# A change to a kernel

A Trainium2 kernel in raw Bass. Each change is traced through the code before it is run; then its result is given, and at the end why.

## The inputs

From the reference program:

~~~python
kernel_name = 'mk_adj_resnorm_d1_adj_r2_8797a3'
_drawn_inputs = setup_inputs
def setup_inputs(seed: int=0):
    np.random.seed(seed)
    _w = jnp.asarray
    def _rec_inputs():
        import jax
        import jax.numpy as jnp
        _gk = jax.random.key(seed)
        x = -0.0002928 + 1 * jax.random.normal(jax.random.fold_in(_gk, 1), (8, 1024, 128), jnp.float32)
        _w = (1.0 + jnp.arange(1024, dtype=jnp.float32)) ** (-0.5)
        _w = _w / _w.mean()
        _pij = jnp.clip(0.0078125 * _w[:, None] * _w[None, :], 0.0, 1.0)
        _a = jax.random.uniform(jax.random.fold_in(_gk, 2), (8, 1024, 1024)) < _pij
        _af = _a.astype(jnp.float32)
        adj = _af
        _nm = jnp.ones((8, 1024), dtype=bool)
        nodemask = jnp.where(_nm, 1.0, 0.0).astype(jnp.float32)
        return (x, adj, nodemask)
    x, adj, nodemask = _rec_inputs()
    def _L0_gnn_setup():
        import jax, jax.numpy as jnp
        import numpy as np
        B, N, C, L = (32, 512, 128, 4)
        def _gru_cell(m, h, w_ih, w_hh, b_ih, b_hh):
            gx = m @ w_ih.T + b_ih
            gh = h @ w_hh.T + b_hh
            xr, xz, xn = jnp.split(gx, 3, axis=-1)
            hr, hz, hn = jnp.split(gh, 3, axis=-1)
            r = jax.nn.sigmoid(xr + hr)
            z = jax.nn.sigmoid(xz + hz)
            n = jnp.tanh(xn + r * hn)
            return (1.0 - z) * n + z * h
        key = jax.random.key(seed)
        ks = jax.random.split(key, 8)
        x = jax.random.normal(ks[0], (B, N, C), dtype=jnp.float32)
        adj = jax.random.randint(ks[1], (B, N, N), 0, 2).astype(jnp.float32)
        mask = jnp.ones((B, N), dtype=jnp.float32)
        s = 1.0 / np.sqrt(C)
        weight = jax.random.uniform(ks[2], (L, C, C), minval=-s, maxval=s, dtype=jnp.float32)
        w_ih = jax.random.uniform(ks[3], (L, 3 * C, C), minval=-s, maxval=s, dtype=jnp.float32)
        w_hh = jax.random.uniform(ks[4], (L, 3 * C, C), minval=-s, maxval=s, dtype=jnp.float32)
        b_ih = jax.random.uniform(ks[5], (L, 3 * C), minval=-s, maxval=s, dtype=jnp.float32)
        b_hh = jax.random.uniform(ks[6], (L, 3 * C), minval=-s, maxval=s, dtype=jnp.float32)
        return {'x': x, 'adj': adj, 'mask': mask, 'weight': weight, 'w_ih': w_ih, 'w_hh': w_hh, 'b_ih': b_ih, 'b_hh': b_hh}
    _L0_gnn_all = _L0_gnn_setup()
    _L0_gnn_in = {k: v for k, v in _L0_gnn_all.items() if k in ('weight', 'w_ih', 'w_hh', 'b_ih', 'b_hh')}
    del _L0_gnn_all
    return {'x': x, 'adj': adj, 'nodemask': nodemask, 'L0_gnn_weight': _L0_gnn_in['weight'], 'L0_gnn_w_ih': _L0_gnn_in['w_ih'], 'L0_gnn_w_hh': _L0_gnn_in['w_hh'], 'L0_gnn_b_ih': _L0_gnn_in['b_ih'], 'L0_gnn_b_hh': _L0_gnn_in['b_hh']}
def setup_inputs(seed=0):
    import zlib
    import numpy as np
    out = dict(_drawn_inputs(seed))
    spreads = {}
    factors = {}
    for name, (base, spread) in spreads.items():
        noise = np.random.default_rng([zlib.crc32(name.encode()), seed]).standard_normal(out[name].shape)
        drawn = base * np.exp(spread * noise) if base else spread * noise
        out[name] = jnp.asarray(drawn.astype(out[name].dtype))
    for name, factor in factors.items():
        out[name] = (out[name] * factor).astype(out[name].dtype)
    return out
~~~

## The kernel

This version passes the check below. Parts that the changes do not touch are left out, as marked.

~~~python
from contextlib import ExitStack
import concourse.bass as bass
from concourse import mybir
F32 = mybir.dt.float32
F32R = mybir.dt.float32r
I32 = mybir.dt.int32
U16 = mybir.dt.uint16
BF16 = mybir.dt.bfloat16
ALU = mybir.AluOpType
ACT = mybir.ActivationFunctionType
AX = mybir.AxisListType
P = 128
EPS = 1e-5
def gnn_kernel(nc, x, adj, nodemask, weight, w_ih, w_hh, b_ih, b_hh, out):
    B, N, C = x.shape
    L = weight.shape[0]
    NB = N // P
    H = N // 2
    HB = NB // 2
    G = 3
    PAIRS = B // 2
    STEPS = 2 * L
    HS = 2 * STEPS
    HS_IN = HS - 4
    LOWBITS = 0xFFF
    ctx = ExitStack()
    with ctx:
        def sb(name, shape, dt=F32):
            return ctx.enter_context(nc.sbuf_tensor(name, shape, dt))
        def sem(name):
            return ctx.enter_context(nc.semaphore(name))
# ... lines 32 to 51 left out
        bias = sb("bias", [P, 2, L * G])
# ... lines 53 to 60 left out
        mv = sb("mv", [P, 2, NB, 2])
        vare = sb("vare", [P, 2, NB])
        mhalf = sb("mhalf", [P, NB])
        rstd = sb("rstd", [P, 2, NB])
        shift = sb("shift", [P, NB])
        p_S = [ctx.enter_context(nc.psum_tensor(f"p_S{h}", [P, H], F32)) for h in range(2)]
        p_r = ctx.enter_context(nc.psum_tensor("p_r", [P, H], F32))
        p_z = ctx.enter_context(nc.psum_tensor("p_z", [P, H], F32))
        p_hn = ctx.enter_context(nc.psum_tensor("p_hn", [P, H], F32))
        p_xn = ctx.enter_context(nc.psum_tensor("p_xn", [P, H], F32))
        p_tr = [ctx.enter_context(nc.psum_tensor(f"p_tr{h}", [P, HB, P], F32)) for h in range(2)]
        p_start = [(p_r, p_z), (p_S[0], p_S[1]), (p_hn, p_xn), (p_r, p_z)]
        p_rows = p_start[L - 1][1][:, G * C:]
        Q = P // 32
        bounce = nc.dram_tensor("bounce", [2, P, H], F32, kind="Internal").ap()
        turned = work[:, 0]
        back = low[:, :].bitcast(F32).rearrange("p (h q j c) -> p h q j c", h=2, q=Q, j=HB)
        def natural(t, s, h):
            return t[:, s, h * HB:(h + 1) * HB].rearrange("p j (q c) -> p q j c", q=Q)
        def flat(t):
            return t[:, :, :].rearrange("p a b -> p (a b)")
# ... lines 82 to 140 left out
        rstd_made = sem("rstd_made")
        y_normed = sem("y_normed")
        shift_made = sem("shift_made")
# ... lines 144 to 168 left out
        CHAIN = 5
# ... lines 170 to 173 left out
        def pairs(eng, body):
            body(0, True, False)
            with eng.Fori(1, PAIRS - 1) as p:
                body(p, False, False)
            body(PAIRS - 1, False, True)
        def general(eng, body, stores=False):
            eng.wait_ge(flag_made, 1)
            inexact = eng.value_load(flag[0:1, 0:1], min_val=0, max_val=1)
            if stores:
                eng.wait_ge(out_stored[0], 16 * PAIRS)
                eng.wait_ge(out_stored[1], 16 * (PAIRS + 2))
            with eng.If(inexact != 0):
                with eng.Fori(0, B) as b:
                    body(b)
                if stores:
                    eng.wait_ge(out_stored[1], 16 * (PAIRS + 2 + B))
        def half(h):
            return slice(h * H, (h + 1) * H)
        def quarter(n):
            return slice(n * H // 2, (n + 1) * H // 2)
        LAST_BLOCKS = (slice(0, HB), slice(HB, HB + HB // 2), slice(HB + HB // 2, NB))
        def wait_adj(eng, graph, j, graph1=False):
            if graph1:
                if j % 2:
                    eng.wait_ge(adj1_ready, j // 2 + 1)
                else:
                    eng.wait_ge(adj_ready, NB + j + 2)
            else:
                eng.wait_ge(adj_ready, NB * graph + j + 1)
        def store_last(eng, n):
            eng.wait_ge(y_normed, B - 1 + n)
            eng.dma_start(out_v[B - 1][:, LAST_BLOCKS[n]], y[:, 1, LAST_BLOCKS[n]]).then_inc(out_stored[1], 16)
        block = ctx.enter_context(nc.Block())
        @block.sync
        def _(sp):
            def load_layer(l):
                sp.dma_start(w_nat[l][:, 0], weight[l]).then_inc(w_in[l], 16)
                sp.dma_start(w_nat[l][:, 1:1 + G], w_ih[l].rearrange("(q p) d -> p q d", p=P)).then_inc(w_in[l], 16)
                sp.dma_start(w_nat[l][:, 1 + G:], w_hh[l].rearrange("(q p) d -> p q d", p=P)).then_inc(w_in[l], 16)
# ... lines 213 to 225 left out
            def next_adj(p, s, first, blocks):
                for j in blocks:
                    sp.wait_ge(adj_checked, NB * (2 * p + 1 + s) + j + 1)
                    wait_adj(sp, 2 * p + 1 + s, j, first and s == 0)
                    sp.dma_start(adj_in[:, j], adj_v[2 * p + 2 + s, j]).then_inc(adj_loaded[j], 16)
            def store(p, s):
                sp.wait_ge(y_normed, 2 * p + s + 1)
                sp.dma_start(out_v[2 * p + s], y[:, s]).then_inc(out_stored[s], 16)
            def load_y(p, s, first):
                if not first:
                    sp.wait_ge(out_stored[s], 16 * p)
                sp.dma_start(y[:, s], x_v[2 * p + s]).then_inc(y_loaded[s], 16)
# ... lines 238 to 255 left out
            def body(p, first, last):
                for g in range(STEPS):
# ... lines 258 to 261 left out
                    if g in (2, 3):
                        if not last:
                            next_adj(p, 0, first, range((g - 2) * HB, (g - 1) * HB))
                        if g == 3 and not first:
                            store(p - 1, 0)
                    elif g == 4:
                        if first:
                            sp.wait_ge(start_tr, L)
                        load_y(p, 0, first)
                    elif g == 5:
                        if not first:
                            store(p - 1, 1)
                    elif g == STEPS - 2:
                        load_y(p, 1, first)
                    if last:
                        pass
# ... lines 278 to 291 left out
            def graph(b):
                sp.dma_start(adj_in[:, :, :], adj_v[b].rearrange("j p n -> p j n")).then_inc(g_loaded, 16)
                sp.dma_start(x_in[:, 0], x_v[b]).then_inc(g_loaded, 16)
                sp.wait_ge(out_stored[1], 16 * (PAIRS + 2) + 16 * b)
                sp.dma_start(y[:, 0], x_v[b]).then_inc(g_loaded, 16)
                sp.wait_ge(g_normed, b + 1)
                sp.dma_start(out_v[b], y[:, 0]).then_inc(out_stored[1], 16)
# ... lines 299 to 319 left out
            def join_weights(l):
                pe.wait_ge(start_copied, l + 1)
                nc.tensor.matmul(p_start[l][0][:, 0:G * C], w_tr[:, l, G * C:], w_tr[:, l, 0:G * C],
                                 start=True, stop=True).then_inc(start_joined, 1)
            def transpose_x(p, s, first):
                pe.wait_ge(x_loaded[s], 16 * (p + 1))
                for h in range(2):
                    if not (first and s == 0):
                        pe.wait_ge(xT_done, 4 * p + 2 * s - 2 + h + 1)
                    for i in range(HB):
                        last = nc.tensor.transpose(p_tr[h][:, i, :], x_in[:, s, h * HB + i], ident[:, :])
                    last.then_inc(x_tr, 1)
# ... lines 332 to 341 left out
            def transpose_h(p, g, h):
                pe.wait_ge(h_new, HS * p + 2 * g + h + 1)
                for i in range(HB):
                    n0 = h * H + i * P
                    last = nc.tensor.transpose(p_tr[h][:, i, :], hT[:, g % 2, n0:n0 + P], ident[:, :])
                last.then_inc(h_tr, 1)
# ... lines 348 to 379 left out
            def product_high(bank, w, l, q, v, start):
                w_h, w_l = w
                cols = slice(q * C, (q + 1) * C)
                nc.tensor.matmul(bank[:, :], w_h[:, l, cols], v[0], start=start, stop=False)
                nc.tensor.matmul(bank[:, :], w_l[:, l, cols], v[0], start=False, stop=False)
            def product_low(bank, w, l, q, v, stop):
                return nc.tensor.matmul(bank[:, :], w[0][:, l, q * C:(q + 1) * C], v[1], start=False, stop=stop)
            def product(bank, w, l, q, v, start, stop):
                product_high(bank, w, l, q, v, start)
                return product_low(bank, w, l, q, v, stop)
# ... lines 390 to 423 left out
            def low_total():
                pe.wait_ge(low_red, 1)
                nc.tensor.matmul(p_S[0][0:1, 0:1], lowf[:, 0:1], ones[:, 0:1], start=True, stop=True).then_inc(low_sum, 1)
            def transpose_last(p, n):
                pe.wait_ge(h_new, HS * p + 2 * STEPS + n)
                bank = (p_tr[1], p_S[0][:, :].rearrange("p (i c) -> p i c", c=C))[n]
                for i in range(HB // 2):
                    n0 = H + quarter(n).start + i * P
                    last = nc.tensor.transpose(bank[:, i, :], hT[:, 1, n0:n0 + P], ident[:, :])
                last.then_inc(h_tr, 1)
            def last_step(p):
                g = STEPS - 1
                pe.wait_ge(flag_made, 1)
                for n in range(2):
                    aggregate_part(p, g, 0, n)
                gates(p, g, 0, False)
                for n in range(2):
                    aggregate_part(p, g, 1, n)
                gates(p, g, 1, False, lambda: transpose_h(p, g, 0))
                for n in range(2):
                    transpose_last(p, n)
# ... lines 445 to 498 left out
        def _(act):
            def copy(dst, src):
                return nc.scalar.activation(dst, src, ACT.Copy)
# ... lines 502 to 504 left out
            def split_w_hh(l):
                act.wait_ge(start_tr, l + 1)
                if l == L - 1:
                    act.wait_ge(rows_out, 1)
                copy(wh_hi[:, l], p_start[l][1][:, 0:G * C])
            def split_joined(l):
                act.wait_ge(start_joined, l + 1)
                copy(wx_hi[:, l], p_start[l][0][:, 0:G * C]).then_inc(start_hi, 1)
            def take_adj(p, s, j, first=False):
                act.wait_ge(adj_loaded[j], 16 * (2 * p + s + 1))
                copy(adj_hi[:, s, j], adj_in[:, j]).then_inc(adj_ready, 2 if first and s == 1 else 1)
            def check_adj(p, s, j):
                act.wait_ge(adj_loaded[j], 16 * (2 * p + s + 1))
                act.wait_ge(adj_checked, NB * (2 * p + s) + j)
                nc.scalar.activation(low_words[:, :], adj_in[:, j].bitcast(U16)[:, ::2], ACT.Copy,
                                     accum_out=low_sums[:, bass.ds(NB * (2 * p + s) + j, 1)]).then_inc(adj_checked, 1)
            def split_x(p, s, first):
                act.wait_ge(x_loaded[s], 16 * (p + 1))
                if not first:
                    act.wait_ge(s_done, HS * (p - 1) + 2 * (STEPS - 2 + s) + 2)
                copy(nat_hi[:, s], x_in[:, s]).then_inc(xnat_hi, 1)
            def take_xT(p, s):
                for h in range(2):
                    act.wait_ge(x_tr, 4 * p + 2 * s + h + 1)
                    copy(hT_hi[:, s, half(h)], flat(p_tr[h])).then_inc(xT_hi, 1)
            def take_back(p, g, h):
                act.wait_ge(bounce_back[h], 16 * (STEPS * p + g + 1))
                copy(natural(nat_hi, g % 2, h), back[:, h]).then_inc(nat_hi_made, 1)
            def free_turned(p, g, h, first):
                if not (first and g == 0):
                    act.wait_ge(bounce_out[h], 16 * (STEPS * p + g))
            def gate(dst, bank, done, made, func, b, p, k):
                act.wait_ge(done, HS * p + k + 1)
                nc.scalar.activation(dst, bank, func, bias=b).then_inc(made, 1)
            def s_high(p, g, h):
                act.wait_ge(s_done, HS * p + 2 * g + h + 1)
                copy(S_hi[:, h], p_S[h][:, :]).then_inc(s_hi_made, 1)
            def h_high(p, g, h):
                act.wait_ge(h_new, HS * p + 2 * g + h + 1)
                copy(hT_hi[:, g % 2, half(h)], hT[:, g % 2, half(h)]).then_inc(h_hi_made, 1)
            def normalise_former(blocks):
                for j in blocks:
                    last = nc.scalar.activation(y[:, 0, j], y[:, 0, j], ACT.Identity, bias=shift[:, j:j + 1],
                                                scale=rstd[:, 0, j:j + 1])
                if blocks.stop == NB:
                    last.then_inc(y0_normed, 1)
            def last_step(p):
                g, l = STEPS - 1, L - 1
                k = 2 * g
                b_r, b_z = bsum[:, G * l:G * l + 1], bsum[:, G * l + 1:G * l + 2]
                b_n = bias[:, 0, G * l + 2:G * l + 3]
                s_high(p, g, 0)
                free_turned(p, g, 0, False)
                gate(r_sb[:, 0], p_r[:, :], r_done, r_act, ACT.Sigmoid, b_r, p, k)
                gate(z_sb[:, 0], p_z[:, :], z_done, z_act, ACT.Sigmoid, b_z, p, k)
                gate(n_sb[:, 0], t_sb[:, 0], t_add, n_act, ACT.Tanh, b_n, p, k)
                s_high(p, g, 1)
                k += 1
                act.wait_ge(shift_made, 1)
                normalise_former(range(0, NB // 4))
                free_turned(p, g, 1, False)
                act.wait_ge(r_done, HS * p + k + 1)
                for n in range(2):
                    nc.scalar.activation(r_sb[:, 1, quarter(n)], p_r[:, quarter(n)], ACT.Sigmoid,
                                         bias=b_r).then_inc(r_act, 1)
                gate(z_sb[:, 1], p_z[:, :], z_done, z_act, ACT.Sigmoid, b_z, p, k)
                for n in range(2):
                    act.wait_ge(t_add, HS * p + k + 1 + n)
                    nc.scalar.activation(n_sb[:, 1, quarter(n)], t_sb[:, 1, quarter(n)], ACT.Tanh,
                                         bias=b_n).then_inc(n_act, 1)
            def body(p, first, last):
                checks = [(p, 1, j) for j in range(NB)] + [(p + 1, 0, j) for j in range(NB) if not last]
                for g in range(STEPS):
# ... lines 578 to 581 left out
                    places = ((),) * 4
                    if g == 0:
                        graph_of = (p, 1)
                        places = ((), (0,), (2, 4), (6,)) if first else ((), (4, 5), (6, 7), ())
                    elif g == STEPS - 2 and not last:
                        graph_of = (p + 1, 0)
                        places = ((), (0,), (1,), (2, 3, 4, 5))
                    elif g == STEPS - 1 and not last:
                        graph_of = (p + 1, 0)
                        places = ((6,), (7,), (), ())
                    def fill(n):
                        for j in places[n]:
                            take_adj(*graph_of, j, first and g == 0)
                        if g and checks:
                            check_adj(*checks.pop(0))
                    if l == 0 and not (first and g == 0):
                        take_xT(p, s)
                    s_high(p, g, 0)
                    if 1 <= g <= STEPS - 2:
                        h_high(p, g - 1, 1)
                    if g == 0:
                        split_x(p, 1, first)
                    elif g == STEPS - 1 and not last:
                        split_x(p + 1, 0, False)
                    fill(0)
                    s_high(p, g, 1)
                    if 1 <= g <= STEPS - 2:
                        take_back(p, g - 1, 0)
                    fill(1)
                    for h in range(2):
                        k = 2 * g + h
                        free_turned(p, g, h, first)
                        gate(r_sb[:, h], p_r[:, :], r_done, r_act, ACT.Sigmoid, bsum[:, G * l:G * l + 1], p, k)
                        gate(z_sb[:, h], p_z[:, :], z_done, z_act, ACT.Sigmoid, bsum[:, G * l + 1:G * l + 2], p, k)
                        if h == 0 and 1 <= g <= STEPS - 2:
                            take_back(p, g - 1, 1)
                        gate(n_sb[:, h], t_sb[:, h], t_add, n_act, ACT.Tanh, bias[:, 0, G * l + 2:G * l + 3], p, k)
                        if h == 0:
                            fill(2)
                            if g == STEPS - 1 and not last:
                                take_adj(p + 1, 1, 0)
                    if l < L - 1:
                        h_high(p, g, 0)
                    fill(3)
                    if g == STEPS - 1 and not last:
                        for j in range(1, 4):
                            take_adj(p + 1, 1, j)
            split_w_hh(0)
            split_w_hh(1)
# ... lines 631 to 638 left out
            for j in range(1, NB):
                if j == NB - 2:
                    take_xT(0, 0)
                take_adj(0, 0, j)
            act.wait_ge(rows_out, 2)
            pairs(act, body)
            normalise_former(range(NB // 4, NB))
            store_last(act, 1)
            def graph(b):
                for h in range(2):
                    act.wait_ge(g_xtr, 2 * b + h + 1)
                    copy(hT[:, 0, half(h)], flat(p_tr[h])).then_inc(g_xT, 1)
                for l in range(L):
                    for h in range(2):
                        act.wait_ge(g_s, 2 * L * b + 2 * l + h + 1)
                        copy(g_S[:, half(h)], p_S[h][:, :]).then_inc(g_s_out, 1)
                    for h in range(2):
# ... lines 656 to 665 left out
        def _(dve):
            def lo(dst, src, hi):
                return nc.vector.tensor_tensor(dst, src, hi.bitcast(F32), ALU.subtract)
# ... lines 669 to 672 left out
            def copy_weights(l):
                dve.wait_ge(start_tr, l + 1)
                nc.vector.tensor_copy(w_tr[:, l], p_start[l][0][:, 0:(1 + G) * C]).then_inc(start_copied, 1)
            def split_weights(l):
                dve.wait_ge(start_hi, l + 1)
                lo(wh_lo[:, l], p_start[l][1][:, 0:G * C], wh_hi[:, l])
                lo(wx_lo[:, l], p_start[l][0][:, 0:G * C], wx_hi[:, l]).then_inc(start_lo, 1)
            def split_x(p, s):
                dve.wait_ge(xnat_hi, 2 * p + s + 1)
                lo(nat_lo[:, s], x_in[:, s], nat_hi[:, s]).then_inc(xnat_lo, 1)
# ... lines 683 to 692 left out
            dve.wait_ge(rows_out, 1)
            nc.vector.tensor_tensor(bsum[:, :], bias[:, 0], bias[:, 1], ALU.add).then_inc(rows_out, 1)
            def check_adj(p, s, j, first=False):
                dve.wait_ge(adj_loaded[j], 16 * (2 * p + s + 1))
                if not (first and s == 0 and j == 0):
                    dve.wait_ge(adj_checked, NB * (2 * p + s) + j)
                nc.vector.tensor_tensor(low[:, :], low[:, :], adj_in[:, j].bitcast(I32),
                                        ALU.bitwise_or).then_inc(adj_checked, 1)
            def take_xT(p, s):
                for h in range(2):
                    dve.wait_ge(xT_hi, 4 * p + 2 * s + h + 1)
                    lo(hT_lo[:, s, half(h)], flat(p_tr[h]), hT_hi[:, s, half(h)]).then_inc(xT_done, 1)
            def take_adj1(j):
                dve.wait_ge(adj_loaded[j], 32)
                nc.vector.tensor_copy(adj_hi[:, 1, j], adj_in[:, j]).then_inc(adj1_ready, 1)
            def turn(p, g, h):
                dve.wait_ge(h_new, HS * p + 2 * g + h + 1)
                nc.vector.transpose(turned[:, h].rearrange("p (m j c) -> p m j c", m=Q, j=HB),
                                    hT[:, g % 2, half(h)].rearrange("p (j r m) -> p m j r", j=HB, m=Q)).then_inc(h_turned, 1)
            def take_back(p, g, h):
                dve.wait_ge(nat_hi_made, HS_IN * p + 2 * g + h + 1)
                lo(natural(nat_lo, g % 2, h), back[:, h], natural(nat_hi, g % 2, h)).then_inc(nat_split, 1)
            def residual(p, s, h, measured=True):
                if h == 0:
                    dve.wait_ge(y_loaded[s], 16 * (p + 1))
                dve.wait_ge(bounce_back[h], 16 * (STEPS * p + STEPS - 2 + s + 1))
                for i in range(HB):
                    j = h * HB + i
                    col = NB * (2 * p + s) + j
                    after = y[:, s, j].rearrange("p (q c) -> p q c", q=Q)
                    last = nc.vector.scalar_tensor_tensor(after, back[:, h, :, i], mask[:, bass.ds(col, 1)], after,
                                                          ALU.mult, ALU.add)
                last.then_inc(y_added, 1)
                if measured:
                    measure(p, s, h)
            def measure(p, s, h):
                dve.wait_ge(y_added, 4 * p + 2 * s + h + 1)
                for i in range(HB):
                    j = h * HB + i
                    last = nc.vector.bn_stats(stats[:, j], y[:, s, j])
                last.then_inc(y_stats, 1)
            def wait_stats(p, s, h):
                dve.wait_ge(y_stats, 4 * p + 2 * s + h + 1)
            def moments(s, h):
                for j in range(h * HB, (h + 1) * HB):
                    last = nc.vector.bn_aggr(mv[:, s, j], stats[:, j])
                if h == 1:
                    last.then_inc(y_aggr, 1)
            def variance_eps(p, s):
                dve.wait_ge(y_aggr, 2 * p + s + 1)
                nc.vector.tensor_scalar(vare[:, s], mv[:, s, :, 1], EPS, None, ALU.add).then_inc(var_eps, 1)
            def normalise(p, s, blocks):
                dve.wait_ge(rstd_made, 2 * p + s + 1)
                for j in blocks:
                    last = nc.vector.tensor_scalar(y[:, s, j], y[:, s, j], mv[:, s, j, 0:1], rstd[:, s, j:j + 1],
                                                   ALU.subtract, ALU.mult)
                if blocks.stop == NB:
                    last.then_inc(y_normed, 1)
            def s_low(p, g, h):
                dve.wait_ge(s_hi_made, HS * p + 2 * g + h + 1)
                lo(S_lo[:, h], p_S[h][:, :], S_hi[:, h]).then_inc(s_split, 1)
            def new_state(p, g, h):
                dve.wait_ge(d_mul, HS * p + 2 * g + h + 1)
                nc.vector.tensor_tensor(hT[:, g % 2, half(h)], n_sb[:, h], t_sb[:, h], ALU.add).then_inc(h_new, 1)
            def h_low(p, g, h):
                dve.wait_ge(h_hi_made, HS_IN * p + 2 * g + h + 1)
                lo(hT_lo[:, g % 2, half(h)], hT[:, g % 2, half(h)], hT_hi[:, g % 2, half(h)]).then_inc(h_split, 1)
            def mask_first():
                dve.wait_ge(adj_checked, NB)
                nc.vector.tensor_scalar(low[:, :], low[:, :], LOWBITS, None, ALU.bitwise_and).then_inc(low_masked, 1)
                dve.wait_ge(low_masked, 1)
                nc.vector.tensor_reduce(low_sums[:, 0:1], low[:, :], AX.X, ALU.max).then_inc(low_first, 1)
            def mask_low():
                dve.wait_ge(adj_checked, B * NB)
                dve.wait_ge(low_first, 1)
                nc.vector.tensor_reduce(lowf[:, :], low_sums[:, :], AX.X, ALU.max).then_inc(low_red, 1)
            def gated(p, k, h, cols, n=0):
                dve.wait_ge(hn_done, HS * p + k + 1)
                dve.wait_ge(r_act, HS * p + k + 1 + n)
                nc.vector.scalar_tensor_tensor(t_sb[:, h, cols], p_hn[:, cols], bias[:, 1, G * L - 1:G * L],
                                               r_sb[:, h, cols], ALU.add, ALU.mult).then_inc(t_mul, 1)
            def candidate(p, k, h, cols, n=0):
                dve.wait_ge(xn_done, HS * p + k + 1)
                dve.wait_ge(t_mul, HS * p + k + 1 + n)
                nc.vector.tensor_tensor(t_sb[:, h, cols], p_xn[:, cols], t_sb[:, h, cols], ALU.add).then_inc(t_add, 1)
            def last_normalise(n):
                dve.wait_ge(rstd_made, B + n)
                for j in range(LAST_BLOCKS[n].start, LAST_BLOCKS[n].stop):
                    last = nc.vector.tensor_scalar(y[:, 1, j], y[:, 1, j], mv[:, 1, j, 0:1], rstd[:, 1, j:j + 1],
                                                   ALU.subtract, ALU.mult)
                last.then_inc(y_normed, 1)
            def last_variance(p, n):
                blocks = LAST_BLOCKS[n]
                dve.wait_ge(y_stats, 4 * p + 2 + n + 1)
                for j in range(blocks.start, blocks.stop):
                    last = nc.vector.bn_aggr(mv[:, 1, j], stats[:, j])
                last.then_inc(y_aggr, 1)
                dve.wait_ge(y_aggr, 2 * p + 1 + n + 1)
                nc.vector.tensor_scalar(vare[:, 1, blocks], mv[:, 1, blocks, 1], EPS, None, ALU.add).then_inc(var_eps, 1)
            def last_half_residual(p):
                dve.wait_ge(y_loaded[1], 16 * (p + 1))
                dve.wait_ge(h_tr, 1)
                for j in range(HB):
                    last = nc.vector.scalar_tensor_tensor(y[:, 1, j], p_tr[0][:, j, :], mask[:, (B - 1) * NB + j:(B - 1) * NB + j + 1],
                                                          y[:, 1, j], ALU.mult, ALU.add)
                last.then_inc(y_added, 1)
            def last_residual(p, n):
                bank = (p_tr[1], p_S[0][:, :].rearrange("p (i c) -> p i c", c=C))[n]
                dve.wait_ge(h_tr, 2 + n)
                for i in range(HB // 2):
                    j = LAST_BLOCKS[1 + n].start + i
                    last = nc.vector.scalar_tensor_tensor(y[:, 1, j], bank[:, i, :], mask[:, (B - 1) * NB + j:(B - 1) * NB + j + 1],
                                                          y[:, 1, j], ALU.mult, ALU.add)
                last.then_inc(y_added, 1)
            def last_measure(p, n):
                dve.wait_ge(y_added, 4 * p + 3 + n + 1)
                for j in range(LAST_BLOCKS[1 + n].start, LAST_BLOCKS[1 + n].stop):
                    last = nc.vector.bn_stats(stats[:, j], y[:, 1, j])
                last.then_inc(y_stats, 1)
            def last_step(p):
                g = STEPS - 1
                k = 2 * g
                whole = slice(0, H)
                s_low(p, g, 0)
                new_state(p, g - 1, 1)
                turn(p, g - 1, 1)
                residual(p, 0, 0)
                gated(p, k, 0, whole)
                candidate(p, k, 0, whole)
                wait_stats(p, 0, 0)
                moments(0, 0)
                s_low(p, g, 1)
                new_state(p, g, 0)
                residual(p, 0, 1)
                wait_stats(p, 0, 1)
                moments(0, 1)
                variance_eps(p, 0)
                dve.wait_ge(rstd_made, B - 1)
                nc.vector.scalar_tensor_tensor(shift[:, :], mv[:, 0, :, 0], -1.0, rstd[:, 0], ALU.mult,
                                               ALU.mult).then_inc(shift_made, 1)
                last_half_residual(p)
                k += 1
                for n in range(2):
                    gated(p, k, 1, quarter(n), n)
                for n in range(2):
                    candidate(p, k, 1, quarter(n), n)
                dve.wait_ge(z_act, HS * p + k + 1)
                nc.vector.tensor_scalar(r_sb[:, 1], z_sb[:, 1], -1.0, 1.0, ALU.mult, ALU.add).then_inc(z_rest, 1)
                measure(p, 1, 0)
                dve.wait_ge(z_rest, 1)
                for n in range(2):
                    dve.wait_ge(n_act, HS * p + k + 1 + n)
                    nc.vector.tensor_tensor(n_sb[:, 1, quarter(n)], r_sb[:, 1, quarter(n)], n_sb[:, 1, quarter(n)],
                                            ALU.mult).then_inc(n_kept, 1)
                for n in range(2):
                    dve.wait_ge(n_kept, n + 1)
                    dve.wait_ge(h_kept, n + 1)
                    cols = slice(H + quarter(n).start, H + quarter(n).stop)
                    nc.vector.tensor_tensor(hT[:, 1, cols], n_sb[:, 1, quarter(n)], t_sb[:, 0, quarter(n)],
                                            ALU.add).then_inc(h_new, 1)
                last_variance(p, 0)
                last_residual(p, 0)
                last_measure(p, 0)
                last_variance(p, 1)
                last_residual(p, 1)
                last_measure(p, 1)
                last_variance(p, 2)
                for n in range(3):
                    last_normalise(n)
            def body(p, first, last):
                checks = [(0, 0, NB - 2), (0, 0, NB - 1)] if first else []
                def fill():
                    if checks:
                        check_adj(*checks.pop(0))
                        if not checks:
                            mask_first()
                def part_of(g, n):
                    i = 2 * ((g - 1) % 2) + n
                    return range(i * (NB // 4), (i + 1) * (NB // 4))
                for g in range(STEPS):
                    l, s = divmod(g, 2)
                    if last and g == STEPS - 1:
# ... lines 875 to 893 left out
                        split_x(p + 1, 0)
                    fill()
                    s_low(p, g, 1)
                    for h in range(2):
                        k = 2 * g + h
                        if h == 0:
                            if ended:
                                residual(*ended, 0)
                                wait_stats(*ended, 0)
                            elif g:
                                take_back(p, g - 1, 0)
                        dve.wait_ge(hn_done, HS * p + k + 1)
                        dve.wait_ge(r_act, HS * p + k + 1)
                        nc.vector.scalar_tensor_tensor(t_sb[:, h], p_hn[:, :], bias[:, 1, G * l + 2:G * l + 3],
                                                       r_sb[:, h], ALU.add, ALU.mult).then_inc(t_mul, 1)
                        if ended:
                            moments(ended[1], h)
                        dve.wait_ge(xn_done, HS * p + k + 1)
                        dve.wait_ge(t_mul, HS * p + k + 1)
                        nc.vector.tensor_tensor(t_sb[:, h], p_xn[:, :], t_sb[:, h], ALU.add).then_inc(t_add, 1)
                        if h == 0:
                            if ended:
                                residual(*ended, 1)
                                wait_stats(*ended, 1)
                            elif g:
                                take_back(p, g - 1, 1)
                            if 1 <= g <= 4 and not first:
                                normalise(p - 1, (g - 1) // 2, part_of(g, 0))
                            if last and g == STEPS - 2:
                                dve.wait_ge(low_sum, 1)
                                nc.vector.tensor_scalar(flag[0:1, :], p_S[0][0:1, 0:1], 0.0, None,
# ... lines 925 to 927 left out
                                take_adj1(1)
                    if first and g == 0:
                        take_adj1(3)
                    if ended:
                        variance_eps(*ended)
                    new_state(p, g, 0)
                    turn(p, g, 0)
                    if l < L - 1:
                        h_low(p, g, 0)
                    if first and g == 0:
                        take_adj1(5)
                    if 1 <= g <= 4 and not first:
                        normalise(p - 1, (g - 1) // 2, part_of(g, 1))
                    fill()
                    if last and g == STEPS // 2:
                        mask_low()
# ... lines 944 to 947 left out
            def graph(b):
                for l in range(L):
                    for h in range(2):
# ... lines 951 to 953 left out
                        nc.vector.scalar_tensor_tensor(t, p_hn[:, :], bias[:, 1, G * l + 2:G * l + 3],
                                                       r_sb[:, 0], ALU.add, ALU.mult).then_inc(g_dve, 1)
                        dve.wait_ge(g_dve, CHAIN * m + 1)
                        nc.vector.tensor_tensor(t, p_xn[:, :], t, ALU.add).then_inc(g_dve, 1)
                        dve.wait_ge(g_n, m + 1)
                        nc.vector.tensor_tensor(t, hT[:, 0, half(h)], n, ALU.subtract).then_inc(g_dve, 1)
                        dve.wait_ge(g_dve, CHAIN * m + 3)
                        nc.vector.tensor_tensor(t, z, t, ALU.mult).then_inc(g_dve, 1)
                        dve.wait_ge(g_dve, CHAIN * m + 4)
                        nc.vector.tensor_tensor(hT[:, 0, half(h)], n, t, ALU.add).then_inc(g_dve, 1)
# ... lines 964 to 992 left out
        def _(pool):
# ... lines 994 to 997 left out
            nc.gpsimd.memset(mhalf[:, :], -0.5)
            def inverse_deviation(p, s):
                pool.wait_ge(var_eps, 2 * p + s + 1)
                nc.gpsimd.tensor_tensor(rstd[:, s], vare[:, s], mhalf[:, :], ALU.pow).then_inc(rstd_made, 1)
            def body(p, first, last):
                for g in range(STEPS):
# ... lines 1004 to 1009 left out
                    for h in range(1 if last and g == STEPS - 1 else 2):
# ... lines 1011 to 1014 left out
                        nc.gpsimd.tensor_tensor(t_sb[:, h], hT[:, s, half(h)], n_sb[:, h],
                                                ALU.subtract).then_inc(d_sub, 1)
                        pool.wait_ge(d_sub, HS * p + k + 1)
                        nc.gpsimd.tensor_tensor(t_sb[:, h], z_sb[:, h], t_sb[:, h],
                                                ALU.mult).then_inc(d_mul, 1)
                    if g == 0 and not first:
                        inverse_deviation(p - 1, 1)
                    elif g == STEPS - 1:
                        inverse_deviation(p, 0)
            pairs(pool, body)
            pool.wait_ge(z_act, HS * PAIRS)
            pool.wait_ge(h_new, HS * PAIRS - 1)
            for n in range(2):
                cols = slice(H + quarter(n).start, H + quarter(n).stop)
                nc.gpsimd.tensor_tensor(t_sb[:, 0, quarter(n)], z_sb[:, 1, quarter(n)], hT[:, 1, cols],
                                        ALU.mult).then_inc(h_kept, 1)
            for n, blocks in enumerate(LAST_BLOCKS):
                pool.wait_ge(var_eps, B + n)
                nc.gpsimd.tensor_tensor(rstd[:, 1, blocks], vare[:, 1, blocks],
                                        mhalf[:, 0:blocks.stop - blocks.start], ALU.pow).then_inc(rstd_made, 1)
            def graph(b):
                pool.wait_ge(g_var, b + 1)
                nc.gpsimd.tensor_tensor(rstd[:, 0], vare[:, 0], mhalf[:, :], ALU.pow).then_inc(g_rstd, 1)
            general(pool, graph)
_INS = ['x', 'adj', 'nodemask', 'L0_gnn_weight', 'L0_gnn_w_ih', 'L0_gnn_w_hh', 'L0_gnn_b_ih', 'L0_gnn_b_hh']
def kernel(**inputs):
# ... lines 1041 to 1046 left out
    for name in _INS:
        a = _np.ascontiguousarray(inputs[name])
        arrays[f"in_{name}_dram"] = a
        args.append(nc.dram_tensor(f"in_{name}_dram", a.shape, _mybir.dt.from_np(a.dtype), kind="ExternalInput").ap())
    out = nc.dram_tensor("out_0_dram", inputs["x"].shape, _mybir.dt.float32, kind="ExternalOutput").ap()
# ... lines 1052 to 1055 left out
~~~

## The check

Each version is built for the chip and then run in the instruction-level simulator with its race detector on. The run must end, and the outputs must be finite and agree with the reference within bounds. A version can fail by a data race, a semaphore race, a deadlock, NaN or inf, wrong values, a read of memory that it has not written, or a refusal by the build. The simulator fills memory that was never written with NaN and refuses most reads of bytes that still belong to an earlier tile. The race detector takes semaphore waits and drains, with what follows from them, as order. Queue order serves between TensorE's matmuls and transposes, except in the row-tile case below; on another engine it does not order a compute instruction's write after an earlier compute instruction's read, whatever the distance. It also counts as data races, when nothing orders them, two engines on one PSUM bank and 32-partition quadrant, reads included; two matmuls from different row tiles of one tiling mode into one bank and quadrant; and two Pool instructions in which different Q7 cores both read or both write the same 16 partitions, the cores being counted from each operand's start partition. A wait on an engine's compute instruction covers its earlier compute instructions. Most reads of SBUF or PSUM bytes last written under another tensor's name are refused, padding included.

## Change 1, to the kernel above

~~~diff
--- before.py
+++ after.py
@@ -62,7 +62,7 @@
         vare = sb("vare", [P, 2, NB])
         mhalf = sb("mhalf", [P, NB])
         rstd = sb("rstd", [P, 2, NB])
-        shift = sb("shift", [P, NB])
+        shift = sb("shift", [P, 2, NB])
         p_S = [ctx.enter_context(nc.psum_tensor(f"p_S{h}", [P, H], F32)) for h in range(2)]
         p_r = ctx.enter_context(nc.psum_tensor("p_r", [P, H], F32))
         p_z = ctx.enter_context(nc.psum_tensor("p_z", [P, H], F32))
@@ -262,15 +262,15 @@
                     if g in (2, 3):
                         if not last:
                             next_adj(p, 0, first, range((g - 2) * HB, (g - 1) * HB))
-                        if g == 3 and not first:
-                            store(p - 1, 0)
                     elif g == 4:
                         if first:
                             sp.wait_ge(start_tr, L)
-                        load_y(p, 0, first)
+                        else:
+                            store(p - 1, 0)
                     elif g == 5:
                         if not first:
                             store(p - 1, 1)
+                        load_y(p, 0, first)
                     elif g == STEPS - 2:
                         load_y(p, 1, first)
                     if last:
@@ -542,10 +542,18 @@
             def h_high(p, g, h):
                 act.wait_ge(h_new, HS * p + 2 * g + h + 1)
                 copy(hT_hi[:, g % 2, half(h)], hT[:, g % 2, half(h)]).then_inc(h_hi_made, 1)
+            def scale_blocks(s, blocks):
+                for j in blocks:
+                    last = nc.scalar.activation(y[:, s, j], y[:, s, j], ACT.Identity, bias=shift[:, s, j:j + 1],
+                                                scale=rstd[:, s, j:j + 1])
+                return last
+            def normalise(p, s, blocks):
+                act.wait_ge(shift_made, 2 * p + s + 1)
+                last = scale_blocks(s, blocks)
+                if blocks.stop == NB:
+                    last.then_inc(y_normed, 1)
             def normalise_former(blocks):
-                for j in blocks:
-                    last = nc.scalar.activation(y[:, 0, j], y[:, 0, j], ACT.Identity, bias=shift[:, j:j + 1],
-                                                scale=rstd[:, 0, j:j + 1])
+                last = scale_blocks(0, blocks)
                 if blocks.stop == NB:
                     last.then_inc(y0_normed, 1)
             def last_step(p):
@@ -560,7 +568,7 @@
                 gate(n_sb[:, 0], t_sb[:, 0], t_add, n_act, ACT.Tanh, b_n, p, k)
                 s_high(p, g, 1)
                 k += 1
-                act.wait_ge(shift_made, 1)
+                act.wait_ge(shift_made, B - 1)
                 normalise_former(range(0, NB // 4))
                 free_turned(p, g, 1, False)
                 act.wait_ge(r_done, HS * p + k + 1)
@@ -582,10 +590,10 @@
                     places = ((),) * 4
                     if g == 0:
                         graph_of = (p, 1)
-                        places = ((), (0,), (2, 4), (6,)) if first else ((), (4, 5), (6, 7), ())
+                        places = ((), (0,), (2, 4), (6,)) if first else ((4, 5), (6,), (7,), ())
                     elif g == STEPS - 2 and not last:
                         graph_of = (p + 1, 0)
-                        places = ((), (0,), (1,), (2, 3, 4, 5))
+                        places = ((), (0,), (1, 2), (3, 4, 5))
                     elif g == STEPS - 1 and not last:
                         graph_of = (p + 1, 0)
                         places = ((6,), (7,), (), ())
@@ -594,37 +602,49 @@
                             take_adj(*graph_of, j, first and g == 0)
                         if g and checks:
                             check_adj(*checks.pop(0))
-                    if l == 0 and not (first and g == 0):
+                        if g in (3, 4) and not first:
+                            blocks = (range(0, 2), range(0), range(2, 5), range(5, NB))[n]
+                            if len(blocks):
+                                normalise(p - 1, g - 3, blocks)
+                    early = first and g == 0
+                    if l == 0 and not early:
                         take_xT(p, s)
                     s_high(p, g, 0)
+                    if not early:
+                        fill(0)
                     if 1 <= g <= STEPS - 2:
                         h_high(p, g - 1, 1)
                     if g == 0:
                         split_x(p, 1, first)
                     elif g == STEPS - 1 and not last:
                         split_x(p + 1, 0, False)
-                    fill(0)
+                    if early:
+                        fill(0)
                     s_high(p, g, 1)
-                    if 1 <= g <= STEPS - 2:
-                        take_back(p, g - 1, 0)
-                    fill(1)
+                    if early:
+                        fill(1)
                     for h in range(2):
                         k = 2 * g + h
                         free_turned(p, g, h, first)
                         gate(r_sb[:, h], p_r[:, :], r_done, r_act, ACT.Sigmoid, bsum[:, G * l:G * l + 1], p, k)
                         gate(z_sb[:, h], p_z[:, :], z_done, z_act, ACT.Sigmoid, bsum[:, G * l + 1:G * l + 2], p, k)
                         if h == 0 and 1 <= g <= STEPS - 2:
-                            take_back(p, g - 1, 1)
+                            take_back(p, g - 1, 0)
+                        if h == 1 and not early:
+                            fill(1)
                         gate(n_sb[:, h], t_sb[:, h], t_add, n_act, ACT.Tanh, bias[:, 0, G * l + 2:G * l + 3], p, k)
                         if h == 0:
-                            fill(2)
-                            if g == STEPS - 1 and not last:
-                                take_adj(p + 1, 1, 0)
+                            if 1 <= g <= STEPS - 2:
+                                take_back(p, g - 1, 1)
+                            if early:
+                                fill(2)
                     if l < L - 1:
                         h_high(p, g, 0)
+                    if not early:
+                        fill(2)
                     fill(3)
                     if g == STEPS - 1 and not last:
-                        for j in range(1, 4):
+                        for j in range(0, 4):
                             take_adj(p + 1, 1, j)
             split_w_hh(0)
             split_w_hh(1)
@@ -712,7 +732,7 @@
             def take_back(p, g, h):
                 dve.wait_ge(nat_hi_made, HS_IN * p + 2 * g + h + 1)
                 lo(natural(nat_lo, g % 2, h), back[:, h], natural(nat_hi, g % 2, h)).then_inc(nat_split, 1)
-            def residual(p, s, h, measured=True):
+            def residual(p, s, h):
                 if h == 0:
                     dve.wait_ge(y_loaded[s], 16 * (p + 1))
                 dve.wait_ge(bounce_back[h], 16 * (STEPS * p + STEPS - 2 + s + 1))
@@ -723,8 +743,6 @@
                     last = nc.vector.scalar_tensor_tensor(after, back[:, h, :, i], mask[:, bass.ds(col, 1)], after,
                                                           ALU.mult, ALU.add)
                 last.then_inc(y_added, 1)
-                if measured:
-                    measure(p, s, h)
             def measure(p, s, h):
                 dve.wait_ge(y_added, 4 * p + 2 * s + h + 1)
                 for i in range(HB):
@@ -741,13 +759,14 @@
             def variance_eps(p, s):
                 dve.wait_ge(y_aggr, 2 * p + s + 1)
                 nc.vector.tensor_scalar(vare[:, s], mv[:, s, :, 1], EPS, None, ALU.add).then_inc(var_eps, 1)
-            def normalise(p, s, blocks):
+            def graph_moments(p, s):
+                for h in range(2):
+                    moments(s, h)
+                variance_eps(p, s)
+            def make_shift(p, s):
                 dve.wait_ge(rstd_made, 2 * p + s + 1)
-                for j in blocks:
-                    last = nc.vector.tensor_scalar(y[:, s, j], y[:, s, j], mv[:, s, j, 0:1], rstd[:, s, j:j + 1],
-                                                   ALU.subtract, ALU.mult)
-                if blocks.stop == NB:
-                    last.then_inc(y_normed, 1)
+                nc.vector.scalar_tensor_tensor(shift[:, s], mv[:, s, :, 0], -1.0, rstd[:, s], ALU.mult,
+                                               ALU.mult).then_inc(shift_made, 1)
             def s_low(p, g, h):
                 dve.wait_ge(s_hi_made, HS * p + 2 * g + h + 1)
                 lo(S_lo[:, h], p_S[h][:, :], S_hi[:, h]).then_inc(s_split, 1)
@@ -817,6 +836,7 @@
                 new_state(p, g - 1, 1)
                 turn(p, g - 1, 1)
                 residual(p, 0, 0)
+                measure(p, 0, 0)
                 gated(p, k, 0, whole)
                 candidate(p, k, 0, whole)
                 wait_stats(p, 0, 0)
@@ -824,12 +844,11 @@
                 s_low(p, g, 1)
                 new_state(p, g, 0)
                 residual(p, 0, 1)
+                measure(p, 0, 1)
                 wait_stats(p, 0, 1)
                 moments(0, 1)
                 variance_eps(p, 0)
-                dve.wait_ge(rstd_made, B - 1)
-                nc.vector.scalar_tensor_tensor(shift[:, :], mv[:, 0, :, 0], -1.0, rstd[:, 0], ALU.mult,
-                                               ALU.mult).then_inc(shift_made, 1)
+                make_shift(p, 0)
                 last_half_residual(p)
                 k += 1
                 for n in range(2):
@@ -866,9 +885,6 @@
                         check_adj(*checks.pop(0))
                         if not checks:
                             mask_first()
-                def part_of(g, n):
-                    i = 2 * ((g - 1) % 2) + n
-                    return range(i * (NB // 4), (i + 1) * (NB // 4))
                 for g in range(STEPS):
                     l, s = divmod(g, 2)
                     if last and g == STEPS - 1:
@@ -894,31 +910,31 @@
                         split_x(p + 1, 0)
                     fill()
                     s_low(p, g, 1)
+                    if not first:
+                        if g == 0:
+                            measure(p - 1, 0, 0)
+                        elif g == 1:
+                            measure(p - 1, 0, 1)
+                        elif g == 2:
+                            measure(p - 1, 1, 1)
                     for h in range(2):
                         k = 2 * g + h
-                        if h == 0:
-                            if ended:
-                                residual(*ended, 0)
-                                wait_stats(*ended, 0)
-                            elif g:
-                                take_back(p, g - 1, 0)
                         dve.wait_ge(hn_done, HS * p + k + 1)
                         dve.wait_ge(r_act, HS * p + k + 1)
                         nc.vector.scalar_tensor_tensor(t_sb[:, h], p_hn[:, :], bias[:, 1, G * l + 2:G * l + 3],
                                                        r_sb[:, h], ALU.add, ALU.mult).then_inc(t_mul, 1)
-                        if ended:
-                            moments(ended[1], h)
                         dve.wait_ge(xn_done, HS * p + k + 1)
                         dve.wait_ge(t_mul, HS * p + k + 1)
                         nc.vector.tensor_tensor(t_sb[:, h], p_xn[:, :], t_sb[:, h], ALU.add).then_inc(t_add, 1)
+                        if ended and h == 0:
+                            residual(*ended, 0)
+                        elif 1 <= g <= STEPS - 2:
+                            take_back(p, g - 1, h)
                         if h == 0:
-                            if ended:
-                                residual(*ended, 1)
-                                wait_stats(*ended, 1)
-                            elif g:
-                                take_back(p, g - 1, 1)
-                            if 1 <= g <= 4 and not first:
-                                normalise(p - 1, (g - 1) // 2, part_of(g, 0))
+                            if g == 2 and not first:
+                                measure(p - 1, 1, 0)
+                            if g in (2, 3) and not first:
+                                make_shift(p - 1, g - 2)
                             if last and g == STEPS - 2:
                                 dve.wait_ge(low_sum, 1)
                                 nc.vector.tensor_scalar(flag[0:1, :], p_S[0][0:1, 0:1], 0.0, None,
@@ -928,16 +944,18 @@
                                 take_adj1(1)
                     if first and g == 0:
                         take_adj1(3)
-                    if ended:
-                        variance_eps(*ended)
                     new_state(p, g, 0)
                     turn(p, g, 0)
+                    if 1 <= g <= 2 and not first:
+                        wait_stats(p - 1, g - 1, 1)
                     if l < L - 1:
                         h_low(p, g, 0)
+                    if ended:
+                        residual(*ended, 1)
                     if first and g == 0:
                         take_adj1(5)
-                    if 1 <= g <= 4 and not first:
-                        normalise(p - 1, (g - 1) // 2, part_of(g, 1))
+                    if 1 <= g <= 2 and not first:
+                        graph_moments(p - 1, g - 1)
                     fill()
                     if last and g == STEPS // 2:
                         mask_low()
@@ -1017,9 +1035,9 @@
                         pool.wait_ge(d_sub, HS * p + k + 1)
                         nc.gpsimd.tensor_tensor(t_sb[:, h], z_sb[:, h], t_sb[:, h],
                                                 ALU.mult).then_inc(d_mul, 1)
-                    if g == 0 and not first:
-                        inverse_deviation(p - 1, 1)
-                    elif g == STEPS - 1:
+                    if g in (1, 2) and not first:
+                        inverse_deviation(p - 1, g - 1)
+                    elif g == STEPS - 1 and last:
                         inverse_deviation(p, 0)
             pairs(pool, body)
             pool.wait_ge(z_act, HS * PAIRS)
~~~

### Trace

1. Hunks in order.
- `shift` becomes `[P, 2, NB]`.
- SP: `store(p - 1, 0)` moves from g=3 to g=4, and `load_y(p, 0)` moves from g=4 to g=5, after `store(p - 1, 1)`.
- ACT: new `scale_blocks` and `normalise` (waits `shift_made`, writes `y`, increments `y_normed`). The last step waits `shift_made` at B-1.
- ACT body: `places`, `fill`, `take_back` and the `take_adj(p + 1, 1, 0)` position change.
- DVE: `residual` loses its inline measure, and `normalise` gives way to `graph_moments` and `make_shift`. `last_step` uses the pieces explicitly.
- DVE body: residual, measure, take_back, moments and make_shift are re-placed.
- Pool: `inverse_deviation` runs at g=1 and g=2 for pair p-1, and at g=7 only in the last pair.

2. `y_added` and `y_stats` counts. The line that sets `ended` is left out; the uses fit (p, 0) at g=7 and (p-1, 1) at g=0. For p=1, graph 0 raises `y_added` to 1 and 2 during g=7 of pair 0, and graph 1 to 3 and 4 during g=0 of pair 1. `measure(0,0,0)` at g=0 needs 1, `measure(0,0,1)` at g=1 needs 2. At g=2 `measure(0,1,1)` needs 4 and `measure(0,1,0)` needs 3. All are raised earlier in DVE's own queue. `y_stats` reaches 2 at g=1, which `wait_stats(p - 1, 0, 1)` requires, and 4 at g=2. Swapping the two halves of graph 1 does no harm, since the only wait is for 4. Last pair: the earlier total is 4p, so `last_step` meets 4p+1 and onward.

3. Does `stats`, which has no graph index, get overwritten while still being read? `measure(p-1,1,1)` at g=2 rewrites blocks 4 to 7 that `moments(0, 1)` read at g=1. DVE queue order alone would not order that write after the read. However, `variance_eps` executes `dve.wait_ge(y_aggr, 2 * p + s + 1)` after the final `bn_aggr`, and that covers every earlier one. The same wait at g=2 protects the next pair. Closed.

4. `y_aggr`, `var_eps`, `rstd_made`, `shift_made`. Pair 1 raises each to 1 (graph 0) and 2 (graph 1); a middle pair p raises them to 2p-1 and 2p; the last pair leaves B-2. `last_step` then makes B-1, where `make_shift(p, 0)` waits rstd_made 2p+1 = B-1 and ACT waits `shift_made` B-1. The remaining `var_eps` waits B+n are for values B to B+2, which the three `last_variance` calls make. The counts agree.

5. Can this chain lock? DVE ends g=1 with var_eps 2p-1; Pool raises rstd_made after its own g=1 halves; DVE waits for it at g=2, h=0. Pool's g=1 halves need ACT's tanh of step 1, which does not depend on DVE's step-2 shift. For graph 1 the same holds one step later: var_eps at the end of DVE g=2, Pool's g=2, DVE's g=3. ACT asks for shift 2p-1 at g=3 and 2p at g=4, each after DVE's preceding step. No cycle.

6. `normalise` on ACT. In `fill`, n=0 gives blocks 0,1; n=1 is empty and skipped; n=2 gives 2,3,4; n=3 gives 5,6,7 with stop NB and the increment. On non-early steps each fill is called once. ACT reads `y`, `shift` (DVE) and `rstd` (Pool). `shift_made` covers DVE's residuals and measures, and DVE had waited on rstd_made, so Pool's write is ordered by what follows. Bias and scale are `[P, 1]` operands, legal for an activation per the ScalarE page of the Trainium skill. The value is y·rstd − mean·rstd, the old normalisation.

7. Reuse of `shift`, `rstd`, `mv`. The next `make_shift(p,0)` is at g=2 of the following pair; ACT's read at g=3 precedes later `r_act` increments DVE has waited for. Pool's rewrite of `rstd` waits on a `var_eps` issued after those. `mv` is rewritten by DVE after `t_mul` waits that cover the old `make_shift` read. The last pair's g=7 rewrite of `rstd[:, 0]` follows the g=3 read by the same route.

8. `y_normed` now has two incrementers. ACT brings it to B-2 at g=4 of the last pair; DVE's `last_normalise` begins after waiting r_act and n_act increments issued later than ACT's. `store_last(n)` waits B-1+n. The increments are ordered, so no semaphore race.

9. `y` reuse by DMA. `store(p - 1, 0)` at g=4 waits 2p-1 and `load_y(p, 0)` at g=5 waits `out_stored[0]` at 16p, which is exactly p stores. `load_y(p, 1)` at g=6 follows `store(p-1,1)`. `residual(p,0,0)` at g=7 waits `y_loaded`. In the first pair the load still follows `start_tr`. SP's wait at g=4 needs only the end of ACT's step 3, and at g=5 the end of step 4; the old waits needed the ends of DVE's steps 2 and 4. Nothing in those ACT steps visibly needs SP work after the store.

10. `take_adj` overwriting `adj_hi`. At g=0 blocks 4 and 5 are now taken after `s_high(p, 0, 0)`, whose `s_done` HS*p+1 implies step 7's aggregates finished. At g=6 the first take comes after `s_high(p,6,1)`. At g=7 the graph-1 takes follow `s_high(p,7,1)`. The order stays 0 to 7, then 0 to 3, then 4 to 7, so `adj_ready` counts keep their meaning.

11. Could the later takes lock? Block 7 at g=0 now follows the h=1 tanh. In the first pair block 6 is already taken at `fill(3)`, after that tanh, so PE evidently need not have step 1's aggregate before gates (0,1), unless a hidden first-only branch differs. Block 7 at g=7 now comes after `free_turned(p, 7, 1)`, which needs the bounce-out of (6,1). SP's `next_adj(p, 1, ...)` and its place relative to that bounce are left out, so this one remains undecided by printed lines.

12. `take_back`. ACT copies half 0 after the h=0 sigmoids and half 1 after the h=0 tanh; DVE splits half 0 after its h=0 `t_add`, half 1 after h=1. `t_add` for h=0 is issued before DVE waits on `nat_hi_made`, so ACT's tanh can proceed. Counts keep the order (g-1,0), (g-1,1). The bounce that refills `back` is in left-out lines; the `nat_split` and `y_added` orders it could wait on are unchanged.

13. Removed names: DVE `normalise`, `part_of` and `measured` have no remaining printed use. The growth of `shift` is 32 bytes per partition.

14. Weighing: no fault appears on printed lines. The riskiest new access is ACT's in-place write of `y`, closed by `act.wait_ge(shift_made, 2 * p + s + 1)` and, towards the store, by `y_normed`. The residual risk is a deadlock through the unseen SP order of step 11. The forecast is that it passes.

Verdict before the run: it passes the check (chance of passing: 80 in 100).

### Result

The version passed the check. It also gave the right result on a Trainium2 chip.

## Why change 1 passed

A near version deadlocked:

~~~text
DeadlockException: Deadlock detected!
simulate(): machine quiescent with 29 timeline(s) still parked — deadlock:
  core 0 I-2047: parked on SemWait { wait: SyncWait { sync_type: semaphore, id: 145, ant_name: Some("r_act"), wait_mode: sem_ge_reg, wait_value: None, wait_reg: Some("PE_tmp_2031") }, receive_overhead_ns: 29 }
  core 0 I-4076: parked on SemWait { wait: SyncWait { sync_type: semaphore, id: 171, ant_name: Some("shift_made"), wait_mode: sem_ge_reg, wait_value: None, wait_reg: Some("Activation_tmp_4073") }, receive_overhead_ns: 8 }
[cut]
~~~

From that version to this one:

~~~diff
--- before.py
+++ after.py
@@ -932,8 +932,8 @@
                             take_back(p, g - 1, h)
                         if h == 0:
-                            if g == 1 and not first:
+                            if g == 2 and not first:
                                 measure(p - 1, 1, 0)
-                            elif g in (3, 4) and not first:
-                                make_shift(p - 1, g - 3)
+                            if g in (2, 3) and not first:
+                                make_shift(p - 1, g - 2)
                             if last and g == STEPS - 2:
                                 dve.wait_ge(low_sum, 1)
~~~

The easiest break is the order between ACT's new wait and DVE's new producer. At g=3 of a later pair, `fill(0)` calls `normalise(p - 1, 0, …)`, which waits `shift_made` at 2p-1 before ACT issues that step's `gate(r_sb[:, h], …)`. DVE's `make_shift` sits after its own `dve.wait_ge(r_act, HS * p + k + 1)` and `t_add` of half 0. It must therefore run one step earlier than ACT asks: `if g in (2, 3) and not first: make_shift(p - 1, g - 2)`. The shift of graph 0 then needs only the `r_act` of step 2, and that of graph 1 only the `r_act` of step 3, while ACT asks for them at steps 3 and 4.

The near version used `elif g in (3, 4)` with `g - 3`. At p=1, g=3, ACT waits `shift_made` at 1 ahead of the increment that takes `r_act` to 23, and DVE waits for 23 before making the shift. The message fits: I-4076 is parked on `shift_made` with an Activation register, and I-2047 (PE) on `r_act`, likely a follower. The DVE wait is not in the printed part.

The rule comes from the code: each engine executes its waits in issue order.

The near version also put `measure(p - 1, 1, 0)` at g=1, ahead of `graph_moments(p - 1, 0)`, which still reads those `stats` blocks. The run locked before any output was compared, so it does not show that effect.

The trace in hindsight. The forecast was right. Step 5 decided it: ACT asks for the shift "at g=3 and 2p at g=4, each after DVE's preceding step", which is the order the near version lacked. Step 3 gives the reason the graph 1 measures must wait until g=2. Step 14 ranked the in-place write of `y` as riskiest, although the near run shows the `shift_made` order was the tighter one. Step 11 left `free_turned(p, 7, 1)` against the unseen SP order open; the pass settles that it does not lock in this run. Steps 2, 11 and 12 rested partly on left-out lines (`ended`, the gates and aggregate order, the bounce).

To carry over. When work moves to another engine behind a new wait, list what the producer itself waits for, and check that the consumer issues those increments before that wait, step by step in each loop.
